# A change to a kernel

A Trainium2 kernel in Tile. Each change is traced through the code before it is run; then its result is given, and at the end why.

## The reference

~~~python
import numpy as np
import jax
import jax.numpy as jnp
def _softmax(x, axis=-1):
    return jax.nn.softmax(x, axis=axis)
def _gelu(x):
    return jax.nn.gelu(x, approximate=True)
def _silu(x):
    return jax.nn.silu(x)
def _sigmoid(x):
    return jax.nn.sigmoid(x)
def _layernorm(x, axis=-1, eps=1e-05):
    m = jnp.mean(x, axis=axis, keepdims=True)
    v = jnp.var(x, axis=axis, keepdims=True)
    return (x - m) / jnp.sqrt(v + eps)
def _scatter_add(tgt, idx, src, axis=0):
    return tgt.at[idx].add(src)
def _segment_sum(src, seg, n):
    return jax.ops.segment_sum(src, seg, n)
kernel_name = 'mk_seq_postln_d1_jaxref_r8_abd0ee'
def setup_inputs(seed: int=0):
    np.random.seed(seed)
    _w = jnp.asarray
    def _L0_attn_setup():
        import jax, jax.numpy as jnp
        import numpy as np
        MAX_WAVELENGTH = 10000.0
        NEG_INF = -1000000000.0
        def apply_rope(x):
            S, D = (x.shape[1], x.shape[-1])
            inv_freq = 1.0 / MAX_WAVELENGTH ** (jnp.arange(0, D, 2, dtype=jnp.float32) / D)
            t = jnp.arange(S, dtype=jnp.float32)[:, None] * inv_freq[None, :]
            emb = jnp.concatenate([t, t], axis=-1)
            cos = jnp.cos(emb)[None, :, None, :].astype(x.dtype)
            sin = jnp.sin(emb)[None, :, None, :].astype(x.dtype)
            x1, x2 = jnp.split(x, 2, axis=-1)
            rotated = jnp.concatenate([-x2, x1], axis=-1)
            return x * cos + rotated * sin
        key = jax.random.key(seed)
        k1, k2, k3 = jax.random.split(key, 3)
        B, S, dim = (2, 256, 128)
        x = jax.random.normal(k1, (B, S, dim), dtype=jnp.float32)
        w_qkv = jax.random.normal(k2, (dim, 3 * dim), dtype=jnp.float32) * dim ** (-0.5)
        w_proj = jax.random.normal(k3, (dim, dim), dtype=jnp.float32) * dim ** (-0.5)
        b_proj = jnp.zeros((dim,), dtype=jnp.float32)
        return {'x': x, 'w_qkv': w_qkv, 'w_proj': w_proj, 'b_proj': b_proj}
    _L0_attn_in = _L0_attn_setup()
    def _L0_ffn_setup():
        import jax, jax.numpy as jnp
        import numpy as np
        N_EMBD = 128
        NUM_EXPERTS = 8
        TOP_K = 2
        D_FF = 4 * N_EMBD
        B, S = (4, 256)
        key = jax.random.key(seed)
        ks = jax.random.split(key, 7)
        scale = lambda fan_in: 1.0 / np.sqrt(fan_in)
        x = jax.random.normal(ks[0], (B, S, N_EMBD), dtype=jnp.float32)
        W_router = jax.random.normal(ks[1], (N_EMBD, NUM_EXPERTS), dtype=jnp.float32) * scale(N_EMBD)
        b_router = jnp.zeros((NUM_EXPERTS,), dtype=jnp.float32)
        W1 = jax.random.normal(ks[2], (NUM_EXPERTS, N_EMBD, D_FF), dtype=jnp.float32) * scale(N_EMBD)
        b1 = jnp.zeros((NUM_EXPERTS, D_FF), dtype=jnp.float32)
        W2 = jax.random.normal(ks[3], (NUM_EXPERTS, D_FF, N_EMBD), dtype=jnp.float32) * scale(D_FF)
        b2 = jnpp = jnp.zeros((NUM_EXPERTS, N_EMBD), dtype=jnp.float32)
        return {'x': x, 'W_router': W_router, 'b_router': b_router, 'W1': W1, 'b1': b1, 'W2': W2, 'b2': b2}
    _L0_ffn_in = _L0_ffn_setup()
    _d = {'L0_attn_x': _L0_attn_in['x'], 'L0_attn_w_qkv': _L0_attn_in['w_qkv'], 'L0_attn_w_proj': _L0_attn_in['w_proj'], 'L0_attn_b_proj': _L0_attn_in['b_proj'], 'L0_ffn_W_router': _L0_ffn_in['W_router'], 'L0_ffn_b_router': _L0_ffn_in['b_router'], 'L0_ffn_W1': _L0_ffn_in['W1'], 'L0_ffn_b1': _L0_ffn_in['b1'], 'L0_ffn_W2': _L0_ffn_in['W2'], 'L0_ffn_b2': _L0_ffn_in['b2']}
    _x0 = _d['L0_attn_x']
    _d['L0_attn_x'] = jax.random.normal(jax.random.fold_in(jax.random.key(seed), 1), (16, 256, 128), dtype=_x0.dtype)
    del _x0
    return _d
def reference(L0_attn_x, L0_attn_w_qkv, L0_attn_w_proj, L0_attn_b_proj, L0_ffn_W_router, L0_ffn_b_router, L0_ffn_W1, L0_ffn_b1, L0_ffn_W2, L0_ffn_b2):
    def _L0_attn_ref(x, w_qkv, w_proj, b_proj):
        import jax, jax.numpy as jnp
        import numpy as np
        MAX_WAVELENGTH = 10000.0
        NEG_INF = -1000000000.0
        def apply_rope(x):
            S, D = (x.shape[1], x.shape[-1])
            inv_freq = 1.0 / MAX_WAVELENGTH ** (jnp.arange(0, D, 2, dtype=jnp.float32) / D)
            t = jnp.arange(S, dtype=jnp.float32)[:, None] * inv_freq[None, :]
            emb = jnp.concatenate([t, t], axis=-1)
            cos = jnp.cos(emb)[None, :, None, :].astype(x.dtype)
            sin = jnp.sin(emb)[None, :, None, :].astype(x.dtype)
            x1, x2 = jnp.split(x, 2, axis=-1)
            rotated = jnp.concatenate([-x2, x1], axis=-1)
            return x * cos + rotated * sin
        B, S, dim = x.shape
        heads = 16
        head_dim = dim // heads
        scale = head_dim ** (-0.5)
        qkv = x @ w_qkv
        qkv = qkv.reshape(B, S, 3, heads, head_dim)
        Q, K, V = (qkv[:, :, 0], qkv[:, :, 1], qkv[:, :, 2])
        Q = apply_rope(Q)
        K = apply_rope(K)
        attn = jnp.einsum('bqhd,bkhd->bhqk', Q, K) * scale
        causal = jnp.tril(jnp.ones((S, S), dtype=bool))[None, None]
        attn = jnp.where(causal, attn, jnp.asarray(NEG_INF, attn.dtype))
        attn = jax.nn.softmax(attn, axis=-1)
        out = jnp.einsum('bhqk,bkhd->bqhd', attn, V).reshape(B, S, dim)
        return out @ w_proj + b_proj
    def _L0_ffn_ref(x, W_router, b_router, W1, b1, W2, b2):
        import jax, jax.numpy as jnp
        import numpy as np
        N_EMBD = 128
        NUM_EXPERTS = 8
        TOP_K = 2
        D_FF = 4 * N_EMBD
        B, S = (4, 256)
        Bv, Sv, D = x.shape
        flat_x = x.reshape(-1, D)
        T = flat_x.shape[0]
        logits = flat_x @ W_router + b_router
        top_vals, top_idx = jax.lax.top_k(logits, TOP_K)
        neg_inf = jnp.full_like(logits, -jnp.inf)
        sparse_logits = neg_inf.at[jnp.arange(T)[:, None], top_idx].set(top_vals)
        router_weights = jax.nn.softmax(sparse_logits, axis=-1)
        final_output = jnp.zeros_like(flat_x)
        for e in range(NUM_EXPERTS):
            expert_mask = jnp.any(top_idx == e, axis=-1)
            h = jax.nn.relu(flat_x @ W1[e] + b1[e])
            y = h @ W2[e] + b2[e]
            w = router_weights[:, e] * expert_mask.astype(x.dtype)
            final_output = final_output + y * w[:, None]
        return final_output.reshape(Bv, Sv, D)
    x = L0_attn_x
    x = _layernorm(x + _L0_attn_ref(x, L0_attn_w_qkv, L0_attn_w_proj, L0_attn_b_proj), axis=-1)
    x = _layernorm(x + _L0_ffn_ref(x, L0_ffn_W_router, L0_ffn_b_router, L0_ffn_W1, L0_ffn_b1, L0_ffn_W2, L0_ffn_b2), axis=-1)
    return x
~~~

## The kernel

This version passes the check below. Parts that the changes do not touch are left out, as marked.

~~~python
from contextlib import ExitStack
import numpy as np
import concourse.bass as bass
import concourse.tile as tile
from concourse import mybir
from concourse.bass import ts
from concourse.masks import make_identity
from concourse._compat import with_exitstack
F32 = mybir.dt.float32
I32 = mybir.dt.int32
AF = mybir.ActivationFunctionType
ALU = mybir.AluOpType
AX = mybir.AxisListType
PSUM = bass.MemoryType.PSUM
DRAM = bass.MemoryType.DRAM
PE, SP = mybir.EngineType.PE, mybir.EngineType.SP
ACT, DVE = mybir.EngineType.Activation, mybir.EngineType.DVE
P = 128
HEADS = 16
HD = 8
GROUPS = 4
EPS = 1e-5
MASKED = -1e30
LEAST, MOST = 2.0**-40, 2.0**40
# ... lines 25 to 41 left out
):
    nc = tc.nc
    V = nc.vector
    B, S, D = x.shape
    E, _, FF = w1.shape
    NT, FC = S // P, FF // P
    const = ctx.enter_context(tc.tile_pool(name="g_const", bufs=1))
    p1 = ctx.enter_context(tc.tile_pool(name="g_p1", bufs=1))
    p2 = ctx.enter_context(tc.tile_pool(name="g_p2", bufs=2))
    ps_a = ctx.enter_context(tc.tile_pool(name="g_ps_a", bufs=2, space=PSUM))
    ps_b = ctx.enter_context(tc.tile_pool(name="g_ps_b", bufs=2, space=PSUM))
    ps_c = ctx.enter_context(tc.tile_pool(name="g_ps_c", bufs=1, space=PSUM))
    wqkv_sb = const.tile([P, 3, D], F32, name="g_wqkv")
    rope_sb = const.tile([P, 2, 2, S], F32, name="g_rope")
    rows_sb = const.tile([P, GROUPS], F32, name="g_rows")
    wproj_sb = const.tile([P, D], F32, name="g_wproj")
    bproj_sb = const.tile([P, D], F32, name="g_bproj")
    wr_sb = const.tile([P, E], F32, name="g_wr")
    br_sb = const.tile([P, E], F32, name="g_br")
    b1_sb = const.tile([P, E, FC], F32, name="g_b1")
    w1_sb = const.tile([P, E, FF], F32, name="g_w1")
    w2_sb = const.tile([P, E, FC, D], F32, name="g_w2")
    b2_sb = const.tile([P, E, D], F32, name="g_b2")
    def row(v, n):
        return v.rearrange("(o d) -> o d", o=1).to_broadcast([P, n])
# ... lines 67 to 79 left out
    ident = const.tile([P, P], F32, name="g_ident")
    make_identity(nc, ident)
    causal = const.tile([P, P], F32, name="g_causal")
# ... lines 83 to 92 left out
    rank = const.tile([P, NT, E], F32, name="g_rank")
    for e in range(E):
        nc.gpsimd.memset(rank[:, :, e : e + 1], float(E - e))
    neg_half = const.tile([P, NT], F32, name="g_neg_half")
    nc.gpsimd.memset(neg_half, -0.5)
    wsw_sb = const.tile([P, 2, D], F32, name="g_wsw")
# ... lines 99 to 103 left out
    def normalize(dst, r):
        mv = p1.tile([P, NT, 2], F32, tag="mv", name="g_mv")
        for t in range(NT):
            st = p1.tile([P, 6], F32, tag="st", name="g_st")
            V.bn_stats(st, r[:, t, :])
            V.bn_aggr(mv[:, t, :], st)
        rstd = p1.tile([P, NT], F32, tag="rstd", name="g_rstd")
# ... lines 111 to 121 left out
    with tc.For_i(0, B, 1) as b:
        xt = p1.tile([P, NT, D], F32, tag="x", name="g_x")
        nc.sync.dma_start(xt, x[bass.ds(b, 1)].rearrange("o (t p) d -> p (o t) d", p=P))
        ps = ps_a.tile([P, S], F32, tag="a", name="g_xT")
        for t in range(NT):
            nc.tensor.transpose(ps[:, ts(t, P)], xt[:, t, :], ident)
        xT = p1.tile([P, S], F32, tag="xT", name="g_xT")
        nc.scalar.copy(xT, ps)
        turned = []
        for s in range(2):
            ps = ps_a.tile([P, 2, S], F32, tag="a", name="g_qk")
            nc.tensor.matmul(ps[:, 0, :], wqkv_sb[:, s, :], xT, start=True, stop=True)
            nc.tensor.matmul(ps[:, 1, :], wsw_sb[:, s, :], xT, start=True, stop=True)
            parts = p1.tile([P, 2, S], F32, tag="parts", name="g_parts")
            V.tensor_tensor(parts, ps, rope_sb[:, s, :, :], ALU.mult)
            qk = p1.tile([P, S], F32, tag=f"qk{s}", name="g_qk")
            V.tensor_tensor(qk, parts[:, 0, :], parts[:, 1, :], ALU.add)
            turned.append(qk)
        qT, kT = turned
        kTm = p1.tile([P, 4, S], F32, tag="kTm", name="g_kTm")
        for j in range(4):
            V.tensor_scalar(kTm[:, j, :], kT, rows_sb[:, j : j + 1], None, ALU.mult)
        va = p1.tile([P, NT, HEADS, HD + 1], F32, tag="va", name="g_va")
        nc.gpsimd.memset(va[:, :, :, HD : HD + 1], 1.0)
        ps = ps_a.tile([P, NT, D], F32, tag="a", name="g_v")
# ... lines 147 to 154 left out
        x1 = p1.tile([P, NT, D], F32, tag="x1", name="g_x1")
        r = p1.tile([P, NT, D], F32, tag="r", name="g_r")
        for q in range(NT):
            nk = (q + 1) * P
            av = ps_c.tile([P, HEADS, 16], F32, tag="av", name="g_av")
            for h in range(HEADS):
                g, j = h // 4, h % 4
                rg = slice(32 * g, 32 * g + 32)
                ps = ps_b.tile([P, nk], F32, tag="sc", name="g_sc")
# ... lines 164 to 168 left out
                nmax = p2.tile([P, 1], F32, tag="nmax", name="g_nmax")
                V.tensor_reduce(nmax, ps, AX.X, ALU.max, negate=True)
                pr = p2.tile([P, nk], F32, tag="pr", name="g_pr")
                nc.scalar.activation(pr, ps, AF.Exp, bias=nmax)
                pst = ps_b.tile([P, q + 1, P], F32, tag="tr", name="g_tr")
                for kt in range(q + 1):
                    nc.tensor.transpose(pst[:, kt, :], pr[:, ts(kt, P)], ident)
                pT = p2.tile([P, q + 1, P], F32, tag="pT", name="g_pT")
# ... lines 177 to 185 left out
            rec = p1.tile([P, HEADS, 1], F32, tag="rec", name="g_rec")
            V.reciprocal(rec, av[:, :, HD : HD + 1])
            o = p1.tile([P, HEADS, HD], F32, tag="o", name="g_o")
# ... lines 189 to 191 left out
            ps = ps_a.tile([P, P], F32, tag="a", name="g_oT")
            nc.tensor.transpose(ps, o.rearrange("p h d -> p (h d)"), ident)
            oT = p1.tile([P, P], F32, tag="oT", name="g_oT")
            nc.scalar.copy(oT, ps)
            ps = ps_a.tile([P, D], F32, tag="a", name="g_proj")
# ... lines 197 to 200 left out
        ps = ps_a.tile([P, S], F32, tag="a", name="g_x1T")
        for t in range(NT):
            nc.tensor.transpose(ps[:, ts(t, P)], x1[:, t, :], ident)
        x1T = p1.tile([P, S], F32, tag="x1T", name="g_x1T")
        nc.scalar.copy(x1T, ps)
        ps = ps_a.tile([P, NT, E], F32, tag="a", name="g_lg")
        for t in range(NT):
            nc.tensor.matmul(ps[:, t, :], x1T[:, ts(t, P)], wr_sb, start=True, stop=True)
        def small(name, last=E):
            return p1.tile([P, NT, last], F32, tag=name, name=f"g_{name}")
        def wide(t):
            return t.to_broadcast([P, NT, E])
# ... lines 213 to 215 left out
        def first_max(v, tag):
            m, key, k = small(f"m{tag}", 1), small(f"key{tag}"), small(f"k{tag}", 1)
            hot = small(f"hot{tag}")
            V.tensor_reduce(m, v, AX.X, ALU.max)
            V.tensor_tensor(key, v, wide(m), ALU.is_equal)
            V.tensor_tensor(key, key, rank, ALU.mult)
            V.tensor_reduce(k, key, AX.X, ALU.max)
            V.tensor_tensor(hot, key, wide(k), ALU.is_equal)
            return m, hot
# ... lines 225 to 231 left out
        nc.scalar.activation(ex, ex, AF.Exp)
        V.tensor_tensor(ex, ex, hot1, ALU.mult)
        total = small("total", 1)
        V.tensor_reduce(total, ex, AX.X, ALU.add)
        V.reciprocal(total, total)
        wt = small("wt")
        V.tensor_tensor(wt, ex, wide(total), ALU.mult)
        acc = p1.tile([P, NT, D], F32, tag="acc", name="g_acc")
        V.tensor_copy(acc, x1)
        for e in range(E):
            hT = p2.tile([P, FC, S], F32, tag="hT", name="g_hT")
            for c in range(FC):
                ps = ps_a.tile([P, S], F32, tag="a", name="g_h")
                nc.tensor.matmul(ps, w1_sb[:, e, ts(c, P)], x1T, start=True, stop=True)
                nc.scalar.activation(hT[:, c, :], ps, AF.Relu, bias=b1_sb[:, e, c : c + 1])
            for t in range(NT):
                ps = ps_a.tile([P, D], F32, tag="a", name="g_y")
                for c in range(FC):
                    nc.tensor.matmul(
                        ps,
                        hT[:, c, ts(t, P)],
                        w2_sb[:, e, c, :],
                        start=(c == 0),
                        stop=(c == FC - 1),
                    )
                y = p2.tile([P, D], F32, tag="y", name="g_y")
                V.tensor_tensor(y, ps, b2_sb[:, e, :], ALU.add)
                V.scalar_tensor_tensor(
                    acc[:, t, :], y, wt[:, t, e : e + 1], acc[:, t, :], ALU.mult, ALU.add
                )
        fin = p1.tile([P, NT, D], F32, tag="fin", name="g_fin")
        normalize(fin, acc)
        nc.sync.dma_start(out[bass.ds(b, 1)].rearrange("o (t p) d -> p (o t) d", p=P), fin)
CHUNKS = [[4, 4, 2], [6]]
WARM = 12
SPARE = 2
RANK = {
    "scatter": 55.0,
    "early": 45.0,
    "block": 150.0,
    "step": 1.0,
    "send": 200.0,
    "back": -500.0,
    "late": 2.0,
}
class Held:
    def __init__(self, pool, tag, shape, dtype, bufs):
        self.pool, self.tag, self.shape, self.dtype, self.bufs = pool, tag, shape, dtype, bufs
        self.t, self.taken, self.left, self.free = None, False, 0, 0.0
        self.writers, self.readers = [], []
    def get(self):
        if self.t is None:
            self.t = self.pool.tile(self.shape, self.dtype, tag=self.tag, name=self.tag)
        return self.t
class Plan:
    SLACK, HOP, GAP = 0.1, 0.12, 0.3
    SETUP, RATE, LANDING = 1.2, 260.0, 0.7
    def __init__(self):
        self.ops, self.rings, self.banks = [], {}, set()
    def tile(self, pool, shape, tag, bufs, dtype=F32):
        return Held(pool, tag, shape, dtype, bufs)
    def op(
        self, engine, cost, rank, fn, reads=(), writes=(), after=(), kb=0.0, part=None, port=None
    ):
        o = {"engine": engine, "cost": cost, "rank": rank, "fn": fn, "kb": kb, "part": part}
        o["port"] = engine == "POOL" if port is None else port
        o["held"], o["writes"] = list(dict.fromkeys([*reads, *writes])), list(writes)
        before = list(after)
        for h in reads:
            before += h.writers
        for h in writes:
            before += [w for w in h.writers if part is None or w["part"] != part] + h.readers
        for h in reads:
            h.readers.append(o)
        for h in writes:
            h.writers.append(o)
        for h in o["held"]:
            h.left += 1
        o["waits"] = before = list({id(b): b for b in before}.values())
        o["n"], o["then"], o["at"] = len(before), [], 0.0
        for b in before:
            b["then"].append(o)
        o["i"] = len(self.ops)
        self.ops.append(o)
        return o
    def order(self):
        free, out = {}, []
        ready = [o for o in self.ops if not o["n"]]
        def wanted(o):
            tiles = [h for h in o["held"] if not h.taken]
            for h in o["writes"]:
                if not h.taken and h.tag in self.banks:
                    for r in h.readers:
                        tiles += [n for n in r["writes"] if not n.taken]
            return list(dict.fromkeys(tiles))
# ... lines 327 to 341 left out
        while ready:
# ... lines 343 to 357 left out
            for h in wanted(o):
                h.taken = True
                self.rings[h.tag].append(h)
            for h in o["held"]:
                h.left -= 1
                h.free = max(h.free, o["end"] + self.HOP)
            for n in o["then"]:
# ... lines 365 to 367 left out
                if not n["n"]:
                    ready.append(n)
            o["start"] = s
            out.append(o)
        assert len(out) == len(self.ops)
        return out
    def emit(self):
        for o in self.order():
            o["fn"]()
# ... lines 377 to 394 left out
):
    nc = tc.nc
    V = nc.vector
    B, S, D = x.shape
    E, _, FF = w1.shape
    NT = S // P
    FC = FF // P
    HW = HEADS // 2
    ROUTED = CHUNKS
    TC = max(max(g) for g in ROUTED) * NT
    x_t = x.rearrange("b (t p) d -> p (b t) d", p=P)
    out_t = out.rearrange("b (t p) d -> p (b t) d", p=P)
    const = ctx.enter_context(tc.tile_pool(name="const", bufs=1))
    p1 = ctx.enter_context(tc.tile_pool(name="p1", bufs=1))
    p2 = ctx.enter_context(tc.tile_pool(name="p2", bufs=2))
    p3 = ctx.enter_context(tc.tile_pool(name="p3", bufs=3))
    p4 = ctx.enter_context(tc.tile_pool(name="p4", bufs=4))
    p6 = ctx.enter_context(tc.tile_pool(name="p6", bufs=6))
    p8 = ctx.enter_context(tc.tile_pool(name="p8", bufs=8))
    dram = ctx.enter_context(tc.tile_pool(name="dram", bufs=1, space=DRAM))
    ps_sc = ctx.enter_context(tc.tile_pool(name="ps_sc", bufs=1, space=PSUM))
    ps_o = ctx.enter_context(tc.tile_pool(name="ps_o", bufs=1, space=PSUM))
    ps_m = ctx.enter_context(tc.tile_pool(name="ps_m", bufs=3, space=PSUM))
    DR, DX = D + E, D + 2
    NOWHERE = 1 << 30
    recs = dram.tile([B, HW, NT * S], F32, name="recs")
    wqk_sb = const.tile([P, 2, D], F32, name="wqk_sb")
    wvr_sb = const.tile([P, DR], F32, name="wvr_sb")
    rope_sb = const.tile([P, 2, 2, S], F32, name="rope_sb")
    rows_sb = const.tile([P, GROUPS], F32, name="rows_sb")
    wproj_sb = const.tile([P, 2, DR], F32, name="wproj_sb")
    br_sb = const.tile([P, 1, E], F32, name="br_sb")
    b1_sb = const.tile([P, E, FC], F32, name="b1_sb")
    b2_sb = const.tile([P, E, D], F32, name="b2_sb")
    w2_sb = const.tile([P, E, FC, D], F32, name="w2_sb")
    mv_sb = const.tile([P, B * NT, 2], F32, name="mv_sb")
    rstd_sb = const.tile([P, B * NT, 1], F32, name="rstd_sb")
    x1_sb = const.tile([P, B * NT, DR], F32, name="x1_sb")
    dens = const.tile([P, B, HW * NT * S // P], F32, name="dens")
# ... lines 434 to 436 left out
    def op(*a, **kw):
        return plans[-1].op(*a, **kw)
    def tile_of(pool, tag, shape, dtype=F32):
        return plans[-1].tile(pool, shape, tag, bufs[pool], dtype)
    def mats(rank, cost, fn, **kw):
        return op("PE", cost, rank, fn, **kw)
    def dma(rank, kb, fn, **kw):
        return op("SP", 0.48, rank, fn, kb=kb, **kw)
    load = nc.sync.dma_start
    marks = [[] for _ in range(B)]
    xs = [tile_of(p6, "x", [P, NT, DR]) for _ in range(B)]
    def load_x(b):
        dma(
            10.0 * b - 60.0 if b else -100.0,
            128,
            lambda: load(xs[b].get()[:, :, 0:D], x_t[:, b * NT : (b + 1) * NT, :]),
            writes=[xs[b]],
        )
    load_x(0)
    qk_op = dma(
        -99.0, 128, lambda: load(wqk_sb, w_qkv[:, 0 : 2 * D].rearrange("d (s e) -> d s e", s=2))
    )
    rope_op = [
        dma(
            -98.0,
            256,
            lambda s=s: load(
                rope_sb[:, :, s, :],
                rope.rearrange("p (a c s) -> p a c s", a=2, c=2)[:, s],
# ... lines 466 to 468 left out
    ]
    rows_op = dma(-97.0, 2, lambda: load(rows_sb, rows))
    vr_ops = [
        dma(-96.0, 64, lambda: load(wvr_sb[:, 0:D], w_qkv[:, 2 * D : 3 * D])),
        dma(-96.0, 4, lambda: load(wvr_sb[:, D:DR], w_router)),
    ]
    ident = const.tile([P, P], F32, name="ident")
    ones = const.tile([P, P], F32, name="ones")
    vaug = [
        const.tile([P, NT, HW, 2, 32], F32, tag=f"va{i}", name=f"va{i}") for i in range(2)
    ]
    before = const.tile([P, P], F32, name="before")
    rank = const.tile([P, TC, E], F32, name="rank")
    NB_MAX = max(max(2 * E - 2 + E - 1, sum(g) * NT + 1 - E) for g in ROUTED)
    first = const.tile([1, NB_MAX, E], F32, name="first")
    less_of = const.tile([1, NB_MAX, E], F32, name="less")
    which_of = const.tile([1, NB_MAX, 1], F32, name="which")
    used, sum_ = const.tile([1, E], F32, name="used"), const.tile([1, E], F32, name="sum")
    twos, step = const.tile([1, E + 1], F32, name="twos"), const.tile([1, E], F32, name="step")
    fill = const.tile([1, E], I32, name="fill")
    over = const.tile([1, len(ROUTED)], F32, name="over")
    any_over = const.tile([1, 1], I32, name="any_over")
    blank = const.tile([P, DX], F32, name="blank")
    begin = [const.tile([P, E], F32, tag=f"begin{r}", name="begin") for r in range(len(ROUTED))]
    eps = const.tile([P, 1], F32, name="eps")
    neg_half = const.tile([P, NT, 1], F32, name="neg_half")
# ... lines 495 to 500 left out
    for va in vaug:
        def clear_va(va=va):
            nc.gpsimd.memset(va, 0.0)
            nc.gpsimd.memset(va[:, :, :, :, HD : HD + 1], 1.0)
        va_ops.append(op("POOL", 1.2, -97.0, clear_va))
    def tables():
        nc.gpsimd.affine_select(
# ... lines 508 to 523 left out
        )
        nc.gpsimd.memset(blank, 0.0)
        nc.gpsimd.memset(blank[:, D : D + 1].bitcast(I32), NOWHERE)
        for chunks, start in zip(ROUTED, begin):
            for e in range(E):
                nc.gpsimd.memset(start[:, e : e + 1], float(e * (sum(chunks) * NT + 1) * P))
    table_op = op("POOL", 5.0, 12.0, tables, after=[ones_op])
    wsw_sb = const.tile([P, 2, D], F32, name="wsw_sb")
    swap_ops = []
    for s in range(2):
        def swap_halves(s=s):
            src = wqk_sb[:, s, :].rearrange("p (h t i) -> p h t i", t=2, i=HD // 2)
            dst = wsw_sb[:, s, :].rearrange("p (h t i) -> p h t i", t=2, i=HD // 2)
            for t in range(2):
                V.tensor_copy(dst[:, :, t, :], src[:, :, 1 - t, :])
        swap_ops.append(op("DVE", 0.6, -90.0 + s, swap_halves, after=[qk_op]))
    proj_ops = []
    for g in range(GROUPS):
        for u in range(2):
            def load_proj(g=g, u=u):
                at = 32 * g + 16 * u
                load(
                    wproj_sb[at : at + HD, :, 0:D],
                    w_proj[32 * g : 32 * g + 32, :].rearrange(
                        "(t u d) e -> u d t e", t=2, u=2
                    )[u],
                )
            proj_ops.append(dma(-60.0, 8, load_proj, after=[clear_proj]))
    proj_ops.append(
        dma(
            -59.0,
            1,
            lambda: load(wproj_sb[HD : HD + 1, 0, 0:D], b_proj.rearrange("(o d) -> o d", o=1)),
            after=[clear_proj],
        )
# ... lines 559 to 561 left out
    cs_sb = const.tile([P, 1, E], F32, name="cs_sb")
    def turn_w():
        for t in range(2):
            nc.tensor.transpose(ps_w.get()[:, t, :], wproj_sb[:, t, 0:D], ident)
    def fold():
        for t in range(2):
            nc.tensor.matmul(
                ps_wr.get()[:, t, :],
                turned_w.get()[:, t, :],
                wvr_sb[:, D:DR],
                start=True,
                stop=True,
            )
        nc.tensor.matmul(ps_wr.get()[:, 2, :], ones, wvr_sb[:, D:DR], start=True, stop=True)
    def fold_out():
        V.tensor_copy(wproj_sb[:, :, D:DR], ps_wr.get()[:, 0:2, :])
        V.tensor_copy(cs_sb, ps_wr.get()[:, 2:3, :])
# ... lines 579 to 589 left out
    for b in range(1, B):
        load_x(b)
    br_op = dma(
        0.0,
        4,
        lambda: load(
            br_sb.rearrange("p o e -> p (o e)"),
            b_router.rearrange("(o e) -> o e", o=1).to_broadcast([P, E]),
        ),
    )
    def load_biases():
        with nc.allow_non_contiguous_dma(reason="a bias per partition, once"):
            load(b1_sb, b1.rearrange("e (c p) -> p e c", p=P))
    def load_w2(e):
        load(w2_sb[:, e, :, :], w2[e].rearrange("(c p) d -> p c d", p=P))
    def late_loads():
        into = b2.rearrange("(o e) d -> o e d", o=1).to_broadcast([P, E, D])
        return [
            dma(20.0, 64, load_biases, after=marks[0]),
            dma(20.0, 512, lambda: load(b2_sb, into), after=marks[1]),
            *[
                dma(20.0 + 5.0 * e, 256, lambda e=e: load_w2(e), after=marks[2 + e // 2])
                for e in range(E)
            ],
        ]
    def moments_of(mv, r):
        st = p4.tile([P, 6], F32, tag="st", name="st")
        V.bn_stats(st, r)
        V.bn_aggr(mv, st)
    def guess(v, y):
        nc.scalar.activation(y, v, AF.Ln, bias=eps)
        nc.scalar.activation(y, y, AF.Exp, scale=-0.5)
    def refine(v, y, n):
        a = p4.tile([P, n * NT, 1], F32, tag="newton", name="newton")
        V.scalar_tensor_tensor(a, v, EPS, y, ALU.add, ALU.mult)
        V.scalar_tensor_tensor(a, a, -0.5, y, ALU.mult, ALU.mult)
        V.scalar_tensor_tensor(y, a, 1.5, y, ALU.add, ALU.mult)
# ... lines 627 to 632 left out
    def attention(b):
# ... lines 634 to 636 left out
        def turn():
            for t in range(NT):
                nc.tensor.transpose(ps_x.get()[:, ts(t, P)], xt.get()[:, t, 0:D], ident)
# ... lines 640 to 645 left out
            def project(s=s, ps=ps):
                for c, w in enumerate((wqk_sb, wsw_sb)):
                    nc.tensor.matmul(
                        ps.get()[:, c, :], w[:, s, :], xT.get(), start=True, stop=True
                    )
            mats(z, 0.96, project, reads=[xT], writes=[ps], after=[swap_ops[s]])
            def turn_parts(s=s, ps=ps, part=part):
                V.tensor_tensor(part.get(), ps.get()[:, 0], rope_sb[:, 0, s, :], ALU.mult)
                V.tensor_tensor(ps.get()[:, 1], ps.get()[:, 1], rope_sb[:, 1, s, :], ALU.mult)
# ... lines 655 to 682 left out
        def project_v():
            for t in range(NT):
                nc.tensor.matmul(
                    ps_v.get()[:, t, :],
                    xT.get()[:, ts(t, P)],
                    wvr_sb,
                    start=True,
                    stop=True,
                )
        def place_v():
            nc.scalar.copy(
                va_t.rearrange("p t w u c -> p t (w u) c")[:, :, :, 0:HD],
                ps_v.get()[:, :, 0:D].rearrange("p t (h d) -> p t h d", d=HD),
            )
            nc.scalar.copy(xt.get()[:, :, D:DR], ps_v.get()[:, :, D:DR])
# ... lines 698 to 700 left out
        for r in range(3):
# ... lines 702 to 705 left out
            pr = tile_of(p2, f"pr{r}", [P, GROUPS, nj, nq])
            probs.append(pr)
            def score(ps=ps, kt=kt, js=js):
                for g in range(GROUPS):
                    rg = slice(32 * g, 32 * g + 32)
                    nc.tensor.matmul(
                        ps.get()[:, g],
                        qk.get()[rg, 1, ts(kt, P)],
                        qTm.get()[rg, js, kt * P : S],
                        start=True,
                        stop=True,
                    )
            def mask(pr=pr, nj=nj):
                nc.gpsimd.affine_select(
                    out=pr.get()[:, :, :, 0:P],
                    in_=pr.get()[:, :, :, 0:P],
                    compare_op=ALU.is_ge,
                    fill=0.0,
                    base=0,
                    pattern=[[0, GROUPS], [0, nj], [1, P]],
                    channel_multiplier=-1,
                )
            marks[b].append(mats(z + RANK["late"], 1.07, score, reads=[qk, qTm], writes=[ps]))
            op(
                "ACT",
# ... lines 731 to 760 left out
        spread = tile_of(p2, "spread", [P, NT, S])
        go = dma(
            z + RANK["late"],
            16,
            lambda: load(den, o.get()[HD : P : 2 * HD].rearrange("r t s -> r (t s)")),
            reads=[o],
        )
        dens_ops.append(go)
        op("DVE", 0.27, z + RANK["late"], lambda: V.reciprocal(rec.get(), den), writes=[rec], after=[go])
        go = dma(z + RANK["late"], 16, lambda: load(recs[b], rec.get()), reads=[rec])
        dma(
            z + RANK["late"],
            256,
            lambda: load(
                spread.get().rearrange("p t s -> p (t s)"),
                recs[b]
# ... lines 777 to 792 left out
        def project_o():
            for q in range(NT):
                for t in range(2):
                    nc.tensor.matmul(
                        ps_p.get()[:, q, :],
                        o.get()[:, t, ts(q, P)],
                        wproj_sb[:, t, :],
                        start=(t == 0),
                        stop=(t == 1),
                    )
        mats(z + RANK["late"], 1.04, project_o, reads=[o], writes=[ps_p], after=[fold_op, *proj_ops])
        tt = slice(b * NT, (b + 1) * NT)
        def residual():
            V.tensor_tensor(x1_sb[:, tt, :], ps_p.get(), xt.get(), ALU.add)
        def stats():
            for t in range(b * NT, (b + 1) * NT):
                moments_of(mv_sb[:, t, :], x1_sb[:, t, 0:D])
        held = op("DVE", 0.45, z + RANK["late"], residual, reads=[ps_p, xt])
        seen.append(op("DVE", 0.83, z + RANK["late"], stats, after=[held]))
        if b in last_of:
            n = last_of[b]
            normalize(b + 1 - n, n, z + RANK["late"], seen[-n:])
    def normalize(b, n, z, before):
        tt = slice(b * NT, (b + n) * NT)
        v, y = mv_sb[:, tt, 1:2], rstd_sb[:, tt, :]
        def scale(b):
            for t in range(b * NT, (b + 1) * NT):
                V.tensor_scalar(
                    x1_sb[:, t, 0:D],
                    x1_sb[:, t, 0:D],
                    mv_sb[:, t, 0:1],
                    rstd_sb[:, t, :],
                    ALU.subtract,
                    ALU.mult,
                )
        go = op("ACT", 0.44, z, lambda: guess(v, y), after=before)
        go = op("DVE", 0.5, z, lambda: refine(v, y, n), after=[go], port=True)
        for i in range(n):
            x1_ops.append(op("DVE", 0.53, z, lambda i=i: scale(b + i), after=[go], port=True))
    class Routed:
        def __init__(self, r, b0, n):
            self.r, self.b0, self.n, self.t0, self.T = r, b0, n, b0 * NT, n * NT
            self.ND = max(0, self.T + 1 - E)
            self.NB = 2 * self.T + E - 1 - 2 * self.ND
            self.room = (self.T + 1) * P
            self.rows = dram.tile([E * self.room + P, DX], F32, tag=f"rows{r}", name="rows")
            self.back = dram.tile([2 * self.T * P, D], F32, tag=f"back{r}", name="back")
            self.dest = const.tile([P, 2, self.T], I32, tag=f"dest{r}", name="dest")
            self.late_wt = const.tile([P, self.T, 1], F32, tag=f"lwt{r}", name="late_wt")
            self.ends = const.tile([1, E], I32, tag=f"ends{r}", name="ends")
            self.expert, self.row = [], []
            for k, n in enumerate((self.NB, self.ND)):
                self.expert.append(const.tile([1, n], I32, tag=f"expert{r}{k}", name="expert"))
                self.row.append(const.tile([1, n], I32, tag=f"row{r}{k}", name="row"))
            self.put, self.counts, self.second = [], None, []
            self.put.append(
                dma(
                    10.0 * b0 + 20.0,
                    64,
                    lambda: self.fill(E * self.room),
                    after=[table_op, *marks[b0]],
                )
            )
        def fill(self, row):
            into = self.rows[row : row + P, :] if isinstance(row, int) else row
            self.own(load(into, blank))
        def own(self, put):
            tc.declare_no_dep(put.ins, group=f"put{self.r}", reason="rows of their own")
            tc.add_to_no_dep_group(f"put{self.r}", put.ins)
    def route(g, b, n):
        T, t0 = n * NT, b * NT
        z = 10.0 * (b + n)
        keep = {}
        tt = slice(t0, t0 + T)
        gt = slice(t0 - g.t0, t0 - g.t0 + T)
        def small(name, last=E):
            keep[name] = t = p2.tile([P, T, last], F32, tag=name, name=name)
            return t
        def wide(t):
            return t.to_broadcast([P, T, E])
        def first_max(v, tag):
            m, key, k = small(f"m{tag}", 1), small(f"key{tag}"), small(f"k{tag}", 1)
            hot = small(f"hot{tag}")
            V.tensor_reduce(m, v, AX.X, ALU.max)
            V.tensor_tensor(key, v, wide(m), ALU.is_equal)
            V.tensor_tensor(key, key, rank[:, :T, :], ALU.mult)
            V.tensor_reduce(k, key, AX.X, ALU.max)
            V.tensor_tensor(hot, key, wide(k), ALU.is_equal)
            return m, hot
        def logits():
            lg, off = small("lg"), small("off")
            V.tensor_tensor(off, wide(mv_sb[:, tt, 0:1]), wide(cs_sb), ALU.mult)
            V.tensor_tensor(lg, x1_sb[:, tt, D:DR], off, ALU.subtract)
            V.tensor_tensor(lg, lg, wide(rstd_sb[:, tt, :]), ALU.mult)
            V.tensor_tensor(lg, lg, wide(br_sb), ALU.add)
        def choose():
            first_max(keep["lg"], "1")
        def choose_next():
            rest = small("rest")
            V.scalar_tensor_tensor(rest, keep["hot1"], -3e38, keep["lg"], ALU.mult, ALU.add)
            first_max(rest, "2")
            V.tensor_tensor(small("hot"), keep["hot1"], keep["hot2"], ALU.add)
            V.tensor_tensor(small("d", 1), keep["m2"], keep["m1"], ALU.subtract)
        psc = tile_of(ps_m, "m", [P, 2, T, E])
        def count():
            nc.tensor.matmul(psc.get()[:, 0], before, keep["hot"], start=True, stop=True)
            nc.tensor.matmul(psc.get()[:, 1], ones, keep["hot"], start=True, stop=True)
        def totals():
            last = begin[g.r] if g.counts is None else g.counts
            st = p2.tile([P, T + 1, E], F32, tag="starts", name="starts")
            V.tensor_copy(st[:, 0, :], last)
            for t in range(T):
                V.tensor_tensor(st[:, t + 1, :], st[:, t, :], psc.get()[:, 1, t, :], ALU.add)
            g.counts = st[:, T, :]
            V.tensor_tensor(small("place"), psc.get()[:, 0], st[:, 0:T, :], ALU.add)
        def places():
            for k, h in enumerate((keep["hot1"], keep["hot2"])):
                V.tensor_tensor(h, h, keep["place"], ALU.mult)
                with nc.allow_low_precision(reason="whole numbers"):
                    V.tensor_reduce(
                        g.dest[:, k, gt].rearrange("p (t o) -> p t o", o=1), h, AX.X, ALU.add
                    )
        def weights_exp():
            nc.scalar.activation(keep["d"], keep["d"], AF.Exp)
        def weights():
            s, w0 = small("s", 1), small("w0", 1)
            V.tensor_scalar(s, keep["d"], 1.0, None, ALU.add)
            V.reciprocal(w0, s)
            V.tensor_copy(x1_sb[:, tt, D + 1 : DX], w0)
            V.tensor_tensor(g.late_wt[:, gt, :], keep["d"], w0, ALU.mult)
        def aims(k):
            nc.gpsimd.iota(
                x1_sb[:, tt, D : D + 1].bitcast(I32),
                pattern=[[2 * NT * P, n], [2, NT]],
                base=2 * (t0 - g.t0) * P + k,
                channel_multiplier=2 * NT,
            )
            if k:
                nc.gpsimd.tensor_copy(x1_sb[:, tt, D + 1 : DX], g.late_wt[:, gt, :])
        def scatter(t, k):
# ... lines 933 to 943 left out
            )
        counted = [g.placed] if b > g.b0 else []
        if b + n < g.b0 + g.n:
            z += RANK["early"]
        chosen = op("DVE", 1.05, z, logits, after=[*x1_ops[b : b + n], br_op, table_op])
        chosen = op("DVE", 1.15, z, choose, after=[chosen])
        chosen = op("DVE", 1.9, z, choose_next, after=[chosen])
# ... lines 951 to 957 left out
        for k in range(2):
            if k:
                aimed = op("POOL", 0.7, z, lambda: aims(1), after=first_put)
            for t in range(t0, t0 + T):
                first_put.append(
                    op(
                        "POOL",
# ... lines 965 to 970 left out
                )
        g.put += first_put
    found = []
    def finish(g):
        z = 10.0 * (g.b0 + g.n)
        one = ones[0:1, 0:1].to_broadcast([1, E])
        def table():
            ends, start = g.counts[0:1, :], begin[g.r][0:1, :]
            V.tensor_copy(g.ends, ends)
            V.tensor_tensor(used, ends, start, ALU.subtract)
        def pairs():
            V.tensor_copy(fill, used)
            V.tensor_scalar(fill, fill, -2 * P, None, ALU.bitwise_and)
            V.tensor_copy(step, fill)
            V.tensor_tensor_scan(sum_, one, step, 0.0, ALU.mult, ALU.add)
            V.tensor_scalar(sum_, sum_, float(2 * P * g.ND), None, ALU.min)
            V.tensor_copy(twos[:, 0:1], sum_[:, 0:1])
            V.tensor_tensor(twos[:, 1:E], sum_[:, 1:E], sum_[:, 0 : E - 1], ALU.subtract)
            V.tensor_scalar(step, twos[:, 0:E], -1.0, float(g.room), ALU.mult, ALU.add)
            V.tensor_scalar(sum_, sum_, 0.5, None, ALU.mult)
        def singles():
# ... lines 992 to 1000 left out
            V.tensor_scalar(
                over[:, g.r : g.r + 1],
                sum_[:, E - 1 : E],
                float(P * (g.NB - SPARE)),
                None,
                ALU.is_gt,
# ... lines 1007 to 1009 left out
            def wide(v):
                return v.rearrange("p (o e) -> p o e", o=1).to_broadcast([1, n, E])
            def experts():
                V.tensor_tensor(less, first[:, :n, :], wide(sum_), ALU.is_ge)
                V.tensor_reduce(which, less, AX.X, ALU.add)
                V.tensor_scalar(
                    g.expert[k].rearrange("p (n o) -> p n o", o=1),
                    which,
                    float(E - 1),
                    None,
                    ALU.min,
                )
# ... lines 1022 to 1037 left out
        def pad(e):
            row = nc.values_load(
                g.ends[0:1, e : e + 1],
                engines=[SP],
                min_val=0,
                max_val=E * g.room - P,
                skip_runtime_bounds_check_because="an expert has a block more than its rows",
            )
            g.fill(g.rows[bass.ds(row, P), :])
        go = op("DVE", 0.3, z, table, after=[g.placed, *found[-1:]])
        g.put += [op("SP", 0.8, z, lambda e=e: pad(e), kb=64, after=[go]) for e in range(E)]
        g.ready, g.known = [None, None], [None, None]
        for k, n, fn, cost in ((1, g.ND, pairs, 1.65), (0, g.NB, singles, 1.6)):
# ... lines 1051 to 1053 left out
            go = g.known[k] = op("DVE", 1.1 + 0.02 * n, z, starts, after=[go])
        found.append(go)
    def number(table, j, most, engine):
        return nc.values_load(
            table[0:1, j : j + 1],
            engines=[engine],
            min_val=0,
            max_val=most,
            skip_runtime_bounds_check_because="never negative, and a minimum was taken",
        )
    def block(g, j, k):
# ... lines 1065 to 1078 left out
        def load_w():
            e = number(expert, j, E - 1, SP)
            load(w.get(), w1[bass.ds(e, 1), :, :].rearrange("o p f -> (o p) f"))
        def load_rows():
            row = number(row_of, j, E * g.room - k * P, SP)
            load(
                rows_in.get()[:, 0:n, :],
                g.rows[bass.ds(row, n * P), :].rearrange("(n p) d -> p n d", p=P),
            )
        def turn():
            for i in range(n):
                into = ps_t.get()[:, 0, i * P : (i + 1) * P]
                nc.tensor.transpose(into, rows_in.get()[:, i, 0:D], ident)
        op("SP", 0.85, z, load_w, kb=256, writes=[w], after=[g.ready[k]])
        op("SP", 0.75, z, load_rows, kb=64 * n, writes=[rows_in], after=[*g.put, g.known[k]])
        mats(z, 0.12 * n + 0.01, turn, reads=[rows_in], writes=[ps_t])
        op(
# ... lines 1096 to 1102 left out
        def first_layer(i):
            for c in range(per):
                nc.tensor.matmul(
                    ps_h[i].get()[:, c, :],
                    w.get()[:, ts(i * per + c, P)],
                    rT.get()[:, 0 : n * P],
                    start=True,
                    stop=True,
                )
        def bend(i):
            e = number(expert, j, E - 1, ACT)
            for c in range(per):
                at = i * per + c
                bias = b1_sb[:, bass.ds(e, 1), at : at + 1].rearrange("p o c -> p (o c)")
                nc.scalar.activation(
                    hT.get()[:, at, 0 : n * P], ps_h[i].get()[:, c, :], AF.Relu, bias=bias
                )
        def second_layer():
            e = number(expert, j, E - 1, PE)
            for i in range(n):
                for c in range(FC):
                    nc.tensor.matmul(
                        ps_y.get()[:, i, :],
                        hT.get()[:, c, i * P : (i + 1) * P],
                        w2_sb[:, bass.ds(e, 1), c, :].rearrange("p o d -> p (o d)"),
                        start=(c == 0),
                        stop=(c == FC - 1),
                    )
        def add_bias():
            e = number(expert, j, E - 1, DVE)
            V.tensor_tensor(
                y.get()[:, 0:n, :],
                ps_y.get()[:, 0:n, :],
                b2_sb[:, bass.ds(e, 1), :].to_broadcast([P, n, D]),
                ALU.add,
            )
        def weigh():
            for i in range(n):
                nc.scalar.activation(
                    yw.get()[:, i, :],
                    y.get()[:, i, :],
                    AF.Copy,
                    scale=rows_in.get()[:, i, D + 1 : DX],
                )
        def send(i):
            put = nc.gpsimd.indirect_dma_start(
                out=g.back[:, :],
                out_offset=bass.IndirectOffsetOnAxis(
                    ap=rows_in.get()[:, i, D : D + 1].bitcast(I32), axis=0
# ... lines 1152 to 1156 left out
            )
            tc.declare_no_dep(put.ins, group=f"back{g.r}", reason="rows of their own")
            tc.add_to_no_dep_group(f"back{g.r}", put.ins)
        for i in range(n):
            mats(z, 0.87 if k else 0.9, lambda i=i: first_layer(i), reads=[rT, w], writes=[ps_h[i]])
        for i in range(n):
# ... lines 1163 to 1171 left out
            )
        g.second.append(mats(z, 0.9 * n, second_layer, reads=[hT], writes=[ps_y], after=ready))
        op("DVE", 0.09 + 0.13 * n, z, add_bias, reads=[ps_y], writes=[y], after=ready)
        op("ACT", 0.32 * n, z, weigh, reads=[y, rows_in], writes=[yw])
# ... lines 1176 to 1179 left out
    def combine(g, sent):
        z0 = 2000.0 + RANK["back"] + 1000.0 * g.r
        last = g.r == len(ROUTED) - 1
        def rows_of(b):
            return slice(g.t0 + b * NT, g.t0 + (b + 1) * NT)
        acc, room = [], tile_of(ps_sc, "sc", [P, GROUPS, 2, S])
        for b in range(g.n):
            if not last:
                acc.append(tile_of(p2, "acc", [P, NT, D]))
            elif b < GROUPS:
                acc.append(tile_of(ps_sc, f"acc{b}", []))
                acc[b].get = lambda b=b: room.get()[:, b].rearrange(
                    "p a (o d) -> p (a o) d", d=D
                )[:, 0:NT, :]
            else:
                acc.append(tile_of(ps_m, "m", [P, NT, D]))
            def begin(b=b):
                rows = x1_sb[:, rows_of(b), 0:D]
                nc.tensor.matmul(
                    acc[b].get(), ident, rows, start=True, stop=False, skip_group_check=True
                )
# ... lines 1201 to 1203 left out
        for b in range(g.n):
# ... lines 1205 to 1208 left out
            def fetch(b=b, ys=ys):
                back = g.back.rearrange("(b p j) d -> b p (j d)", p=P, j=2 * NT)
                load(ys.get().rearrange("p t k d -> p (t k d)"), back[b])
            def add(b=b, ys=ys):
                a = acc[b].get()
# ... lines 1214 to 1226 left out
            def stats(b=b, mv=mv):
                for n in range(NT):
                    moments_of(mv.get()[:, n, :], acc[b].get()[:, n, :])
            def power(mv=mv, rstd=rstd):
                nc.gpsimd.tensor_scalar(rstd.get(), mv.get()[:, :, 1:2], EPS, None, ALU.add)
                nc.gpsimd.tensor_tensor(rstd.get(), rstd.get(), neg_half, ALU.pow)
            def shift(mv=mv, rstd=rstd, off=off):
                V.scalar_tensor_tensor(
                    off.get(), mv.get()[:, :, 0:1], -1.0, rstd.get(), ALU.mult, ALU.mult
                )
            def scale(b=b, rstd=rstd, off=off, yout=yout):
                for n in range(NT):
                    nc.scalar.activation(
                        yout.get()[:, n, :],
                        acc[b].get()[:, n, :],
                        AF.Identity,
                        bias=off.get()[:, n, :],
                        scale=rstd.get()[:, n, :],
                    )
# ... lines 1246 to 1273 left out
            op("ACT", 0.76, z, scale, reads=[acc[b], rstd, off], writes=[yout])
            dma(
                z,
                128,
                lambda b=b, yout=yout: load(out_t[:, rows_of(b), :], yout.get()),
                reads=[yout],
            )
    def keep_warm():
        g = groups[-1]
        idle = tile_of(ps_o, "ps_o", [P, NT, S])
        def turn_over():
            nc.tensor.matmul(
                idle.get()[:, 0, :], ident, rope_sb[:, 0, 0, :], start=True, stop=True
            )
        for i in range(WARM):
            mats(2900.0, 0.43, turn_over, writes=[idle], after=g.second)
    def check():
        z, flat = 10.0 * B + 100.0, dens.rearrange("p b f -> p (b f)")
        good, count = tile_of(p2, "spread", [P, NT, S]), const.tile([P, 1], F32, name="count")
        psg = tile_of(ps_m, "m", [1, 1])
        def within():
            t = good.get().rearrange("p t s -> p (t s)")
            V.tensor_scalar(t, flat, LEAST, None, ALU.is_ge)
            V.scalar_tensor_tensor(t, flat, MOST, t, ALU.is_le, ALU.mult)
            V.tensor_reduce(count, t, AX.X, ALU.add)
        def total():
            nc.tensor.matmul(psg.get(), count, ones[:, 0:1], start=True, stop=True)
        def missing():
            V.tensor_scalar(spoiled, psg.get(), -1.0, float(B * HEADS * S), ALU.mult, ALU.add)
        def exceeded():
            with nc.allow_low_precision(reason="0 or 1"):
                V.tensor_reduce(any_over, over, AX.X, ALU.max)
# ... lines 1306 to 1309 left out
    def leftover():
        some = nc.values_load(any_over[0:1, 0:1])
        with tc.If(some > 0):
            plans.append(Plan())
            for g in groups:
                sent = []
                for j in range(g.NB - SPARE, g.NB):
                    sent += block(g, j, 0)
                combine(g, sent)
            for o in plans[-1].ops:
                o["fn"]()
    for b in range(B):
        attention(b)
    late = late_loads()
    b0, groups = 0, []
    for r, chunks in enumerate(ROUTED):
        g = Routed(r, b0, sum(chunks))
        for n in chunks:
            route(g, b0, n)
            b0 += n
        finish(g)
        sent = []
        for k, blocks in ((1, g.ND), (0, g.NB - SPARE)):
            for j in range(blocks):
                sent += block(g, j, k)
        combine(g, sent)
        groups.append(g)
    check()
    keep_warm()
# ... lines 1339 to 1343 left out
def kernel_body(ctx: ExitStack, tc: tile.TileContext, *args: bass.AP):
    pool = ctx.enter_context(tc.tile_pool(name="flag", bufs=1))
    spoiled = pool.tile([1, 1], I32, name="spoiled")
    main_path(tc, spoiled, *args)
    bad = tc.nc.values_load(spoiled[0:1, 0:1])
    with tc.If(bad > 0):
        general_path(tc, *args)
_INS = [
# ... lines 1352 to 1362 left out
_OUTS = [((16, 256, 128), "float32")]
def _rope(S):
    inv = (1.0 / np.float32(10000.0) ** (np.arange(0, HD, 2, dtype=np.float32) / HD)).astype(np.float32)
    t = np.arange(S, dtype=np.float32)[None, :] * np.concatenate([inv, inv])[:, None]
    sign = np.where(np.arange(HD) < HD // 2, -1.0, 1.0)[:, None]
    cos, sin = np.cos(t.astype(np.float64)), sign * np.sin(t.astype(np.float64))
    scale = HD**-0.5
    one = np.concatenate([cos * scale, sin * scale, cos, sin], axis=1)
    return np.tile(one, (HEADS, 1)).astype(np.float32)
def _rows():
    return (np.arange(P)[:, None] % 32 // HD == np.arange(4)[None, :]).astype(np.float32)
def kernel(**inputs):
# ... lines 1375 to 1381 left out
    for name, a in given.items():
        arrays[f"in_{name}_dram"] = a
        args.append(
            nc.dram_tensor(
# ... lines 1386 to 1388 left out
    for i, (shape, dtype) in enumerate(_OUTS):
        dt = mybir.dt.from_np(np.dtype(dtype))
        args.append(nc.dram_tensor(f"out_{i}_dram", shape, dt, kind="ExternalOutput").ap())
# ... lines 1392 to 1397 left out
~~~

## The check

Each version is built for the chip and then run in the instruction-level simulator with its race detector on. The run must end, and the outputs must be finite and agree with the reference within bounds. A version can fail by a data race, a semaphore race, a deadlock, NaN or inf, wrong values, a read of memory that it has not written, or a refusal by the build. The simulator fills memory that was never written with NaN and refuses most reads of bytes that still belong to an earlier tile. Tile gives a tile its slot at its first write; tiles of one tag take their slots in the order in which the code first writes them, while other ready work may be reordered; a deadlock over slots is found when the kernel is built.

## Change 1, to the kernel above

~~~diff
--- before.py
+++ after.py
@@ -264,7 +264,7 @@
         nc.sync.dma_start(out[bass.ds(b, 1)].rearrange("o (t p) d -> p (o t) d", p=P), fin)
 CHUNKS = [[4, 4, 2], [6]]
 WARM = 12
-SPARE = 2
+SPARE = 6
 RANK = {
     "scatter": 55.0,
     "early": 45.0,
@@ -853,6 +853,8 @@
                     after=[table_op, *marks[b0]],
                 )
             )
+            for q in range(2 * self.T):
+                self.put.append(dma(10.0 * b0 + 20.0, 64, lambda q=q: load(self.back[q * P : q * P + P, :], blank[:, 0:D]), after=[table_op, *marks[b0]]))
         def fill(self, row):
             into = self.rows[row : row + P, :] if isinstance(row, int) else row
             self.own(load(into, blank))
~~~

### Trace

1. Hunks.
 - `SPARE = 6` replaces 2. It moves the bound of the main single-block loop `g.NB - SPARE`, the `over` threshold `P * (g.NB - SPARE)`, and the range in `leftover`.
 - The second hunk adds 2*T SP-queue DMAs per group, each writing `self.back[q*P : q*P+P, :]` from `blank[:, 0:D]`. They are appended to `self.put`. No new tile, tag or PSUM bank appears.

2. Counts. Group 0 has T = 20, ND = 13, NB = 40+7-26 = 21. Group 1 has T = 12, ND = 5, NB = 24+7-10 = 21. The main path now runs singles j = 0..14 instead of 0..18, and `leftover` runs j = 15..20 instead of 19..20. Together they still cover 0..20, with no gap or overlap.

3. Is the leftover path now taken? Group 0 routes 5120 rows, or 40 blocks of rows. Pairs take at most 26, so 14 remain, and partial last blocks of eight experts add about four: about 18 singles. Group 1 has 24 - 10 = 14, plus about four. Both are near 18, above 15 and usually within 19. The flag `sum_ > P*(NB-SPARE)` is therefore very likely set, and code that was probably skipped before now executes.

4. What does the main `combine` read for rows not yet sent? `fetch` loads `back[b]` whole, from [2*T*P, D]. Without the fill, about three blocks per group would be unwritten. The fill covers q = 0..39, rows 0..5119, for group 0 and q = 0..23, rows 0..3071, for group 1. That is exactly the whole tensor each time. `lambda q=q` binds each index.

5. Who writes the source? `nc.gpsimd.memset(blank, 0.0)` in `tables` writes all DX columns. NOWHERE goes only to column D, outside 0:D. `after=[table_op, ...]` places the fill later in emission, and Tile adds the semaphore. Both sides are [128,128] F32, so an SP DMA needs no cast. At most a few hundred row descriptors per fill arise, far below 65,535 per engine.

6. Can a fill land after a send and erase a result? The Trainium skill says two DMAs are not ordered by queue, so a semaphore is needed. `load_rows` has `after=[*g.put, g.known[k]]`, and `send` uses `rows_in`, so every fill is emitted before any send. The fill calls `load` directly and does not join group `back{r}`. Send declares `out=g.back[:, :]`, overlapping each fill, so the tracked WAW remains. The same rule must keep `fetch` behind sends, as it too is a non-member.

7. Is the partial main result finite? Missing rows add zero to `x1_sb`. The variance stays that of an already normalized row plus perhaps one expert, so the power at -0.5 is finite. Its output is temporary.

8. Does `leftover` still hold its inputs? `g.rows`, `g.expert` and `g.row` are DRAM or const tiles sized by NB = 21, and `experts` covers `:n` with n = NB. `combine` starts from `x1_sb[..., 0:D]`, which `begin` only reads. `aims(1)` changed only columns D and D+1, after which the rows were already scattered. Weights w2, b1 and b2 are const.

9. Leftover sends against main sends and main fetches. Main and leftover sends are in one no-dep group, but their blocks are disjoint, so index rows differ; padding rows hold NOWHERE. Main `fetch` against a leftover send is a WAR with a non-member, which Tile orders. The second store to `out_t` is a plain WAW on DRAM, also tracked. `leftover` sits in `tc.If`, scheduled as a discrete unit.

10. Slots. Leftover functions are called in program order: a block's ops are all traced before the next block's, so six blocks reuse rings as two did. Group 1's accumulators are four views of one `sc` tile and two `m` tiles of three, independent of SPARE. The main plan loses four blocks per group; `keep_warm` waits on `g.second`, still nonempty. The rank and `ready` lines inside `block`, and parts of `singles`, `starts`, `add` and `send`, are left out, so a dependence on the block count there is not visible.

11. Does the threshold match the units? `sum_` is in rows, and P*(21-6) = 1920 rows is 15 blocks. `exceeded` takes the max over both groups, and `leftover` then redoes both. A group not over would run idle blocks, and `combine` gives the same result.

12. Weighing. No fault is found in printed lines. The riskiest access is the whole-`back` fetch with unsent rows; the q loop fills them, and the later `combine` rewrites `out`. The remaining risk is the leftover path with its hidden lines. The forecast is a pass.

Verdict before the run: it passes the check (chance of passing: 77 in 100).

### Result

The version passed the check.

## Why change 1 passed

A near version produced NaN or inf:

~~~text
NonfiniteError: back_133 has 8832 nan elements, 13.4765625%
~~~

From that version to this one:

~~~diff
--- before.py
+++ after.py
@@ -854,4 +854,6 @@
                 )
             )
+            for q in range(2 * self.T):
+                self.put.append(dma(10.0 * b0 + 20.0, 64, lambda q=q: load(self.back[q * P : q * P + P, :], blank[:, 0:D]), after=[table_op, *marks[b0]]))
         def fill(self, row):
             into = self.rows[row : row + P, :] if isinstance(row, int) else row
~~~

The risk is the first `combine`. It runs before `leftover`, and `load(ys.get().rearrange("p t k d -> p (t k d)"), back[b])` takes every row of one batch entry. With `SPARE = 6`, singles stop after 15 blocks (21 - 6), so rows in later blocks are not yet sent.

The near version differs only in lacking the `q` loop. Its message fits such a fetch: 8832 / 0.134765625 = 65536 elements, which is 512 rows of 128, and 8832 / 128 = 69 rows unwritten. The group is not named.

The added loop writes zeros over all 2*T*P rows. `*g.put` in the wait of `load_rows` puts the fills ahead of each block's rows in the plan, and `send` takes its indices from those rows. The fill and the fetch stay outside group `back{g.r}`, so Tile still tracks fill against send and send against fetch.

The first result is therefore finite but incomplete. `any_over` then opens `tc.If(some > 0)`, where blocks 15 to 20 are sent and `combine` rewrites `out`. The deciding rules are the check's statement that unwritten memory is NaN and, from the code, that `fetch` reads whole entries.

On a chip. No chip run of this version is shown, and a pass in the simulator leaves that open.

The trace in hindsight. The forecast was right. Step 4 decided it: `fetch` reads all of `back[b]`, and 40 or 24 fills cover it; step 6 adds the order. Step 8 is false in "after which the rows were already scattered": `aims(1)` waits on the first round in `first_put`, and the `k = 1` scatters come after it; all of them come before the group's first `load_rows`, through `*g.put`, and so before `leftover`. Step 8 is also false in saying that `g.rows` is sized by NB: its rows are `E * self.room + P`, with `room` from `self.T + 1`, and only the `k = 0` tables of `g.expert` and `g.row` have NB entries. The conclusion that the inputs hold is unchanged. The near run settles the doubt in step 3, which rested on an estimate: some group needs more than 15 singles, so the leftover path runs. Steps 3 and 10 lean on left-out lines of `singles` and `block`, and step 6 on partly left-out `send`. The exact number of blocks per group stays unshown.

To carry over. When a change moves work from a main path into a conditional second pass, check that every buffer the main path still reads whole has a finite value in the skipped rows, and that this fill is ordered before the real writes.
